# A change to a kernel

A Trainium2 kernel in raw Bass. Each change is traced through the code before it is run; then its result is given, and at the end why.

## The inputs

From the reference program:

~~~python
kernel_name = 'mk_gnn_preln_d2_gnn_r8_3ab9ff'
~~~

The reference program's inputs, by name, type and shape:

~~~text
x: float32 [12500, 64]
src: int32 [400000]
dst: int32 [400000]
edge_attr_64: float32 [400000, 64]
edge_weight: float32 [400000]
L0_gnn_W: float32 [64, 64]
L0_gnn_b: float32 [64]
L1_gnn_global_attr: float32 [512, 64]
L1_gnn_W1: float32 [192, 64]
L1_gnn_b1: float32 [64]
L1_gnn_W2: float32 [64, 64]
L1_gnn_b2: float32 [64]
L1_gnn_W3: float32 [64, 64]
L1_gnn_b3: float32 [64]
L1_gnn_g1: float32 [64]
L1_gnn_bt1: float32 [64]
L1_gnn_g2: float32 [64]
L1_gnn_bt2: float32 [64]
L1_gnn_g3: float32 [64]
L1_gnn_bt3: float32 [64]
~~~

## The kernel

This version passes the check below. Parts that the changes do not touch are left out, as marked.

~~~python
import concourse.bass as bass
from concourse import mybir
from contextlib import ExitStack
N = 12500
E = 400000
D = 64
P = 128
B = -(-N // P)
LAST = N - (B - 1) * P
NPAD = B * P
W = D + 1
T = 25
TT = E // P
CS = TT // T
# ... lines 15 to 22 stand in the diff
TA = 18
NT = (E - EG) // P
NB = NT // TA
SPAN = 7
KEY = SPAN * B
KH = KEY // 2
RA = TA * SPAN
NI = (NB - 2) // 2
UNIT = 1024
UT = UNIT // P
NU = -(-E // UNIT)
NP = 496
# ... lines 35 to 38 left out
GB = B // NG
GC = GB * D
GP = GB // 2
COLS = B // 2 * P
BAD = P - LAST
H0 = 4 * P
# ... lines 45 to 50 stand in the diff
    f32, bf16, f16, i32 = mybir.dt.float32, mybir.dt.bfloat16, mybir.dt.float16, mybir.dt.int32
    ALU, ACT, AX = mybir.AluOpType, mybir.ActivationFunctionType, mybir.AxisListType
    ds = bass.ds
    src_v = src.rearrange("(p t) -> p t", p=P)
    ea_v = ea.rearrange("(p t) d -> p (t d)", p=P)
    chunk_of = [a[0:EG].rearrange("(c t) -> c t", t=TG) for a in (src, dst, ew)]
    tile_v = [a[EG:E].rearrange("(t e) -> t e", e=P) for a in (src, dst, ew)]
    all_v = [a.rearrange("(c t) -> c t", t=T) for a in (src, dst, ew)]
    dst_chunks = dst[0:EG].rearrange("(c e) -> c e", e=P * TG)
    dst_batches = dst[EG:E].rearrange("(b e) -> b e", e=P * TA)
# ... lines 61 to 68 left out
    with ctx:
        def sb(name, shape, dt=f32):
            return ctx.enter_context(nc.sbuf_tensor(name, shape, dt))
        def sem(name):
            return ctx.enter_context(nc.semaphore(name))
        VT = sb("VT", [P, (B + 1) * P])
        AT = sb("AT", [P, (B + 1) * P])
        Hs = sb("Hs", [P, B * D])
# ... lines 77 to 90 stand in the diff
        ld = S1[:, EB:EB + LR * UT * W].rearrange("p (q t w) -> p q t w", q=LR, t=UT)
# ... lines 92 to 104 stand in the diff
        def pair_bufs(a):
            v = a.rearrange("p (k q n) -> p k q n", k=4, q=2)
# ... lines 107 to 112 stand in the diff
        seen = sb("seen", [P, KB], f16)
        digits = sb("digits", [2, KB], f16)
        digit_w = sb("digit_w", [2, P], f16)
        Xr = sb("Xr", [P, 2, KB])
        iota_r = sb("iota_r", [P, KB], f16)
        gsrc_i = sb("gsrc_i", [P, 2, T], i32)
        gdst_i = sb("gdst_i", [P, 2, T], i32)
        gew = sb("gew", [P, 2, T])
        drel = sb("drel", [P, T])
        prel = sb("prel", [P, 2, UT])
        iota_i = sb("iota_i", [P, P], i32)
        iota_f = sb("iota_f", [P, P])
        iota_b = sb("iota_b", [P, P], bf16)
# ... lines 126 to 128 left out
        pmod_i = sb("pmod_i", [P, 1], i32)
        pmod_f = sb("pmod_f", [P, 1])
        ident = sb("ident", [P, P])
        fold = sb("fold", [P, P])
        before = sb("before", [P, P])
# ... lines 134 to 142 stand in the diff
        beta_i = sb("beta_i", [1, NP], i32)
        tau_i = sb("tau_i", [1, NP], i32)
        mm_i = sb("mm_i", [P, 2], i32)
        mm_f = sb("mm_f", [P, 2])
        tmm_i = sb("tmm_i", [NB, 2, TA], i32)
# ... lines 148 to 170 left out
        iota_k = sb("iota_k", [P, KEY], f16)
        rown = sb("rown", [P, 1])
        roh = sb("roh", [P, P])
        MT_sb = sb("MT_sb", [D, RA])
# ... lines 175 to 192 stand in the diff
        gcol = sb("gcol", [D, 1])
        brow = sb("brow", [P, D])
        vecs = sb("vecs", [P, 9])
        Ws = sb("Ws", [P, P])
# ... lines 197 to 204 left out
        PS = ctx.enter_context(nc.psum_tensor("PS", [P, 8 * 512], f32))
        def bank(n, width, parts_n=P):
            return PS[0:parts_n, n * 512:n * 512 + width]
        A_ps = [[bank(2 * q + h, KH) for h in range(2)] for q in range(2)]
        rank_ps = bank(4, KB)
        MT_ps = bank(5, RA, D)
        small_ps = bank(6, 16)
        M_ps = PS[0:RA, 6 * 512 + 64:6 * 512 + 128]
# ... lines 213 to 220 stand in the diff
        win_ps = [bank(n, P, D) for n in (0, 1)]
        pair_ps = [bank(n, P, W) for n in (2, 3)]
        f_ps = bank(7, P, D)
        T_ps = [PS[:, j * P:(j + 1) * P] for j in range(GP)]
        T_all = PS[:, 0:GC]
        V_ps = [PS[:, 1024 + j * P:1024 + (j + 1) * P] for j in range(GP)]
        V_all = PS[:, 1024:1024 + GC]
        Z_ps = [bank(4, H0), bank(5, H1)]
        s_in = sem("x_loaded")
        s_src = sem("src_loaded")
        s_w = sem("weights_loaded")
        s_da = sem("dst_loaded")
# ... lines 233 to 243 stand in the diff
        s_cu = sem("pair_counts_summed")
        s_cc = sem("pair_masks_ready")
        s_bp2 = sem("pair_tables_product")
        s_pt = sem("pair_tables_ready")
# ... lines 248 to 253 left out
        s_es = [sem(f"edge_rows_loaded_{q}") for q in range(UB)]
        s_sc = [sem(f"edge_rows_scattered_{q}") for q in range(UB)]
        s_srcf = sem("src_column_ready")
# ... lines 257 to 284 left out
        s_gm = [sem("chunk_loaded_even"), sem("chunk_loaded_odd")]
        s_g = [sem("gathered_even"), sem("gathered_odd")]
        s_S = sem("chunk_one_hots_ready")
        s_wp = sem("chunk_product")
        s_wa = sem("chunk_added")
        s_ld = [sem(f"unit_loaded_{q}") for q in range(LR)]
        s_oh = sem("pair_one_hots_ready")
# ... lines 292 to 327 left out
        def _(sp):
            def load_rows(c, q):
                sp.dma_start(es[:, q, :, 0:D],
                             ea_v[:, ds(c * T * D, T * D)].rearrange("p (t d) -> p t d", d=D)).then_inc(s_es[q], 16)
# ... lines 332 to 335 left out
            def load_batch(b, q):
                sp.wait_ge(s_ak, b - 1)
                for n in range(3):
                    a = tile_v[n][ds(b * TA, TA), :]
                    sp.dma_start(arow_i[:, q, n, :], a.bitcast(i32) if n == 2 else a).then_inc(s_al[q], 16)
            def load_chunk(c, q):
# ... lines 342 to 349 stand in the diff
            for n, w in enumerate((w0, w1[0:D, :], w1[D:2 * D, :], w2, w3)):
                for o in (0, D):
                    sp.dma_start(Wd[o:o + D, n, o:o + D], w).then_inc(s_w, 16)
# ... lines 353 to 355 left out
                    for o in (0, D):
                        sp.dma_start(vecs[o:o + D, n:n + 1], v.rearrange("(d o) -> d o", o=1)).then_inc(s_w, 16)
                sp.dma_start(gcol[:, :], gattr[0:1, :].rearrange("o d -> d o")).then_inc(s_w, 16)
# ... lines 359 to 372 stand in the diff
                sp.dma_start(hv[:, i * GB:(i + 1) * GB, :],
                             Hs[:, i * GC:(i + 1) * GC].rearrange("p (b d) -> p b d", d=D)).then_inc(s_Ho[i % 2], 16)
                if i == 1:
                    sp.wait_ge(s_bs, 1)
                    sp.dma_start(base_d, base_f[0:CA, :]).then_inc(s_bso, 16)
                    sp.dma_start(basei_d, base_w[0:CA, :]).then_inc(s_bso, 16)
                    sp.wait_ge(s_bso, 32)
                    sp.dma_start(bases_i[:, :], basei_d.rearrange("(o c) f -> o (c f)", o=1)).then_inc(s_bl, 16)
                    with nc.allow_non_contiguous_dma(reason="one row for all partitions"):
                        sp.dma_start(bases[:, :], base_d.rearrange("(o c) f -> o (c f)", o=1).broadcast_to([P, 2 * CA])).then_inc(s_bl, 16)
            def refill(c, q, rounds):
                sp.wait_ge(s_sc[q], 16 * T * rounds)
# ... lines 385 to 397 left out
            def load_unit(p, q):
                r = sp.value_load(tau_i[0:1, ds(p, 1)], min_val=0, max_val=(NU - 1) * P)
                sp.dma_start(ld[:, q, :, :].rearrange("p t w -> p (t w)"), units_v[ds(r, P), :]).then_inc(s_ld[q], 16)
            def next_unit(p, q):
# ... lines 402 to 408 stand in the diff
            with sp.Fori(0, NL) as i:
                for j in range(PPC):
                    next_unit(2 * PPC * i + LR + j, j % LR)
# ... lines 412 to 415 left out
            def load_reciprocals(h):
                with nc.allow_non_contiguous_dma(reason="one row for 64 partitions"):
                    sp.dma_start(Hs[0:D, :], rec_d[:, h * COLS:(h + 1) * COLS].broadcast_to([D, COLS])).then_inc(s_rl, 16)
            for c in range(2 * NL + 2, CA):
                next_chunk(c, c % 2)
                if c == 2 * NL + 3:
                    sp.wait_ge(s_vt, 1)
                    sp.dma_start(cnt_d, VT[D:W, 0:NPAD]).then_inc(s_cs, 16)
# ... lines 424 to 435 left out
            sp.wait_ge(s_wa, CA + 2)
# ... lines 437 to 442 left out
            for i in range(NG):
                sp.wait_ge(s_o, i + 1)
                rows = o_rows[:, i % 2, :].rearrange("p (b d) -> p b d", d=D)
                nb = GB if i < NG - 1 else GB - 1
                sp.dma_start(o_v[:, i * GB:i * GB + nb, :], rows[:, 0:nb, :]).then_inc(s_out[i % 2], 16)
# ... lines 448 to 451 left out
        def _(pool):
            g = nc.gpsimd
            g.iota(iota_i[:, :], pattern=[[1, P]], base=0, channel_multiplier=0)
            g.iota(pid_i[:, :], pattern=[[0, 1]], base=0, channel_multiplier=1)
            g.iota(iotar_i.rearrange("p (b s) -> p b s", s=ST), pattern=[[1, B], [0, ST]], base=0, channel_multiplier=0)
            g.iota(iotak_i, pattern=[[1, KEY]], base=0, channel_multiplier=0)
# ... lines 458 to 463 stand in the diff
                pool.wait_ge(s_col, c + 1)
                pool.sem_inc(s_pace, 1)
                for t in range(T):
# ... lines 467 to 469 left out
            def gather(c, q, rounds):
                pool.wait_ge(s_gm[q], 48 * rounds)
                pool.wait_ge(s_wp, c + 1)
                pool.sem_inc(s_pace, 1)
                for t in range(TG):
                    pool.indirect_dma_start(
                        out=gat[:, q, t * D:(t + 1) * D], out_offset=None, in_=h_tab,
                        in_offset=bass.IndirectOffsetOnAxis(ap=gsrc_i[:, q, t:t + 1], axis=0)).then_inc(s_g[q], 16)
# ... lines 478 to 488 left out
            pool.wait_ge(s_wa, CA + 2)
# ... lines 490 to 498 left out
        def _(act):
            act.wait_ge(s_const, 1)
            def column(c, q, rounds):
                act.wait_ge(s_es[q], 16 * rounds)
                nc.scalar.copy(es[:, q, :, D], src_f[:, ds(c * T, T)]).then_inc(s_col, 1)
# ... lines 504 to 506 left out
            def deviation(n, q):
                act.wait_ge(s_var, n + 1)
                nc.scalar.activation(ln_r[:, q, :], ln_v[:, q, :], ACT.Sqrt, bias=eps_t[:, :], scale=1.0 / D).then_inc(s_std, 1)
# ... lines 510 to 515 stand in the diff
            square(0, xc1[:, 0, :], sq1[:, 0, :])
            for i in range(NG):
                if i + 1 < NG:
# ... lines 519 to 522 left out
            def tile_weights(b, k):
                for h in range(2):
                    act.wait_ge(s_ap, 2 * (TA * b + k) + h + 5)
                    nc.scalar.copy(A_out[:, h * (B // 2):(h + 1) * (B // 2), k * SPAN:(k + 1) * SPAN],
                                   A_ps[k % 2][h].rearrange("p (h d) -> p h d", d=SPAN)).then_inc(s_ke, 1)
            def batch_rows(b):
                act.wait_ge(s_Hd, b + 1)
                nc.scalar.copy(MT_sb[:, :], MT_ps).then_inc(s_MT, 1)
            def batch_columns(b):
                act.wait_ge(s_Mp, b + 1)
                nc.scalar.copy(M_sb[0:RA, :], M_ps).then_inc(s_Ms, 1)
# ... lines 534 to 566 left out
            for n in range(3):
# ... lines 568 to 575 left out
                nc.scalar.activation(sq_s[:, 0:COLS - BAD], Rl[:, 0:COLS - BAD], ACT.Square, bias=st[:, 2:3],
                                     accum_out=st[:, 3:4])
                nc.scalar.activation(sq_s[0:D, COLS - BAD:COLS], Rl[0:D, COLS - BAD:COLS], ACT.Square,
                                     bias=st[0:D, 2:3], accum_out=st[0:D, 4:5]).then_inc(s_dev, 1)
# ... lines 580 to 582 left out
        def _(dve):
            V = nc.vector
            def fence():
                V.drain()
# ... lines 587 to 599 left out
            V.drain().then_inc(s_zero, 1)
            dve.wait_ge(s_iota, 1)
            V.tensor_copy(iota_f[:, :], iota_i[:, :])
# ... lines 603 to 609 stand in the diff
            V.tensor_single_scalar(mod_i[:, :], iota_i[:, :], D - 1, ALU.bitwise_and)
            V.tensor_single_scalar(pmod_i[:, :], pid_i[:, :], D - 1, ALU.bitwise_and)
            fence()
            V.tensor_copy(mod_f, mod_i[:, :])
            V.tensor_copy(pmod_f[:, :], pmod_i[:, :])
            V.tensor_scalar(ident[:, :], iota_f[:, :], pid_f[:, :], None, ALU.is_equal)
            V.tensor_scalar(before[:, :], iota_f[:, :], pid_f[:, :], None, ALU.is_gt)
            V.tensor_scalar(before_h[:, :], iota_f[:, :], pid_f[:, :], None, ALU.is_gt)
            V.tensor_scalar(digit_w[:, :], ones[0:2, :], pid_f[0:2, :], None, ALU.mult)
# ... lines 619 to 624 stand in the diff
            fence()
            V.tensor_reduce(slot_of[:, :], slot_m, AX.X, ALU.add)
            V.drain().then_inc(s_const, 1)
            V.drain().then_inc(s_ap, 4)
            V.drain().then_inc(s_ke, 4)
            V.drain().then_inc(s_Hs, 1)
            V.drain().then_inc(s_wp, 2)
            V.drain().then_inc(s_wa, 2)
            V.drain().then_inc(s_pa, 2)
            V.drain().then_inc(s_fok, 1)
            V.drain().then_inc(s_fm, 1)
            def one_hots(k, n):
                V.tensor_tensor(O[:, n % 3, :].rearrange("p (b s) -> p b s", s=ST),
                                iota_r[:, :].rearrange("p (b s) -> p b s", s=ST),
                                hi_b[:, ds(k * ST, ST)].unsqueeze(1).broadcast_to([P, B, ST]),
                                ALU.is_equal).then_inc(s_O, 1)
            def rank(k, n, q, last=False):
                j = n % KS
                dve.wait_ge(s_L, k + 1)
                V.tensor_tensor(Xr[:, n % 2, :], O[:, n % 3, :], rank_ps, ALU.mult).then_inc(s_X, 1)
                if not last:
                    V.tensor_tensor(seen[:, :], seen[:, :], O[:, n % 3, :], ALU.add)
                    one_hots(k + 1, n + 1)
                fence()
                V.tensor_reduce(pos_f[:, j * ST:(j + 1) * ST], Xr[:, n % 2, :].rearrange("p (b s) -> p s b", s=ST), AX.X, ALU.add)
                if j == KS - 1:
# ... lines 651 to 694 stand in the diff
            V.scalar_tensor_tensor(out=digits[:, :], in0=dig_f[:, 0, :], scalar=pid_f[0:2, :], in1=dig_f[:, 1, :],
# ... lines 696 to 701 stand in the diff
            V.tensor_scalar(sti[:, 1:2], stf[:, 1:2], 1.0, None, ALU.subtract)
            fence()
            V.tensor_single_scalar(sti[:, 2:3], sti[:, 0:1], UNIT - 1, ALU.bitwise_and)
            V.tensor_single_scalar(sti[:, 1:2], sti[:, 1:2], 10, ALU.arith_shift_right)
# ... lines 706 to 715 left out
            V.tensor_tensor(stf[:, 6:7], stf[:, 6:7], stf[:, 2:3], ALU.mult)
            fence()
            V.tensor_tensor(stf[:, 3:4], stf[:, 3:4], stf[:, 2:3], ALU.mult)
            V.drain().then_inc(s_cn, 1)
            dve.wait_ge(s_cu, 1)
# ... lines 721 to 733 stand in the diff
            dve.wait_ge(s_da, 48)
            tiles_b = dst_rest.rearrange("b (t e) -> b t e", e=P)
            V.tensor_reduce(mm_i[0:CA, 0:1], dst_all, AX.X, ALU.min)
            V.tensor_reduce(mm_i[0:CA, 1:2], dst_all, AX.X, ALU.max)
            V.tensor_reduce(tmm_i[:, 0, :], tiles_b, AX.X, ALU.min)
# ... lines 739 to 758 left out
            V.drain().then_inc(s_bs, 1)
# ... lines 760 to 762 left out
            V.drain().then_inc(s_nw, 1)
            def mean_and_centre(xg, xc):
# ... lines 765 to 768 left out
                V.tensor_tensor(by_block(xc), by_block(xg), ln_m[:, :].unsqueeze(2).broadcast_to([P, GB, D]),
                                ALU.subtract).then_inc(s_xc, 1)
            def normalise(n, q, xc, sq, hg):
                dve.wait_ge(s_sq, n + 1)
                V.tensor_reduce(ln_v[:, q, :], by_block(sq), AX.X, ALU.add).then_inc(s_var, 1)
# ... lines 774 to 776 left out
                V.scalar_tensor_tensor(out=by_block(hg), in0=by_block(xc), scalar=0.0,
                                       in1=ln_q[:, :].unsqueeze(2).broadcast_to([P, GB, D]),
                                       op0=ALU.max, op1=ALU.mult).then_inc(s_h, 1)
            def table_rows(i):
                dve.wait_ge(s_Hp, i + 1)
                V.tensor_tensor(by_block(Hs[:, i * GC:(i + 1) * GC]), by_block(V_all),
                                brow[:, :].unsqueeze(1).broadcast_to([P, GB, D]), ALU.add).then_inc(s_Hs, 1)
# ... lines 784 to 796 left out
            V.tensor_tensor(bias[:, 0:1], small_ps[:, 1:2], vecs[:, 0:1], ALU.add).then_inc(s_b1, 1)
# ... lines 798 to 801 left out
            def keys(b, q, rounds):
                dve.wait_ge(s_al[q], 48 * rounds)
# ... lines 804 to 814 left out
                V.scalar_tensor_tensor(out=arow[:, 0, :], in0=ahl_i[:, 0, :], scalar=float(SPAN), in1=arow[:, 0, :],
                                       op0=ALU.mult, op1=ALU.add).then_inc(s_ak, 1)
# ... lines 817 to 840 left out
            def tiles(b, before=None):
                for k in range(TA):
                    dve.wait_ge(s_ap, 2 * (TA * b + k) + 2)
                    V.tensor_scalar(khot[:, k % 2, :], iota_k[:, :], acol[:, k:k + 1], None, ALU.is_equal)
                    for n in range(3):
                        last = V.tensor_scalar(wlo[:, k % 2, n, :], iota_b[:, :], acol[:, TA + k:TA + k + 1],
                                               aw_f[:, n, k:k + 1], ALU.is_equal, ALU.mult)
                    last.then_inc(s_kh, 1)
                    if k == 9:
                        if before is not None:
                            add_batch(before)
                        V.tensor_scalar(roh[0:RA, :], iota_f[0:RA, :], rown[0:RA, :], None, ALU.is_equal).then_inc(s_ro, 1)
# ... lines 853 to 879 left out
            for n in range(5, 10):
                rank(k + n, n + UB * KS, n // KS, n == 9)
            add_batch(NB - 1)
            dve.wait_ge(s_Hd, NB)
# ... lines 884 to 900 stand in the diff
                a = AT[0:D, ds(to, P)]
                V.tensor_tensor(a, a, win_ps[0], ALU.add)
                V.drain().then_inc(s_wa, 1)
            def add_chunk_odd(c):
                to = dve.value_load(bases_i[0:1, ds(2 * c, 1)], min_val=0, max_val=N - 1)
                dve.wait_ge(s_wp, c + 3)
                a = AT[0:D, ds(to, P)]
                V.tensor_tensor(a, a, win_ps[1], ALU.add)
                V.drain().then_inc(s_wa, 1)
            def pair(p, j, rounds):
                q = j % LR
# ... lines 912 to 920 stand in the diff
                a = VT[0:W, ds(to, P)]
                V.tensor_tensor(a, a, pair_ps[j % 2], ALU.add)
                V.drain().then_inc(s_pa, 1)
# ... lines 924 to 936 left out
            for q in range(1, LR):
                dve.wait_ge(s_ld[q], 16 * NP // LR)
            V.drain().then_inc(s_vt, 1)
            for c in range(2 * NL + 1, CA):
                (add_chunk_odd if c % 2 == 0 else add_chunk)(c - 1)
                chunk(c, c % 2, c // 2 + 1)
                if c == 2 * NL + 2:
# ... lines 944 to 948 left out
                    V.tensor_tensor(cnt_s[:, :], cnt_s[:, :], node_f[:, :], ALU.mult).then_inc(s_rc, 1)
                if c in (2 * NL + 4, 2 * NL + 6):
# ... lines 951 to 953 left out
                    V.tensor_tensor(v, v, Hs[0:D, :], ALU.mult).then_inc(s_ve, 1)
                if c == 2 * NL + 6:
                    fence()
                    V.memset(X2[:, (B - 1) * D:B * D], 0.0)
                    V.drain().then_inc(s_zero, 1)
            add_chunk(CA - 1)
            extra = dve.value_load(nf_i[0:1, 0:1], min_val=0, max_val=CS)
            with dve.If(extra > 0), dve.Fori(0, extra) as i:
                dve.wait_ge(s_fl, 48 * i + 48)
                dve.wait_ge(s_fd, 16 * T * i + 16 * T)
                rows = xgat.rearrange("p (t d) -> p t d", d=D)
# ... lines 965 to 967 left out
                with dve.Fori(0, B) as j:
                    dve.wait_ge(s_fm, i * B + j + 1)
                    V.tensor_tensor(Sx.rearrange("p (t i) -> p t i", i=P), iota_f[:, :].unsqueeze(1).broadcast_to([P, T, P]),
                                    drel[:, :].unsqueeze(2).broadcast_to([P, T, P]), ALU.is_equal).then_inc(s_fs, 1)
# ... lines 972 to 976 left out
                V.drain().then_inc(s_fok, 1)
            V.drain().then_inc(s_rest, 1)
# ... lines 979 to 992 left out
            for n in range(3):
# ... lines 994 to 996 left out
                V.tensor_reduce(st[:, 0:1], Rl, AX.X, ALU.add).then_inc(s_sum, 1)
                dve.wait_ge(s_tot, n + 1)
                V.tensor_scalar(st[:, 1:2], small_ps[:, 2:3], 1.0 / N, None, ALU.mult)
                V.tensor_scalar(st[:, 2:3], small_ps[:, 2:3], -1.0 / N, None, ALU.mult).then_inc(s_mean, 1)
                dve.wait_ge(s_dev, n + 1)
                V.tensor_tensor(st[:, 5:6], st[:, 3:4], st[:, 4:5], ALU.add).then_inc(s_vp, 1)
# ... lines 1003 to 1011 left out
                V.tensor_tensor(st[:, 11:12], vecs[:, 6 + n:7 + n], st[:, 10:11], ALU.subtract).then_inc(s_bn, 1)
                if n < 2:
                    V.tensor_scalar(Ws[:, :], Wd[:, 3 + n, :], st[:, 9:10], None, ALU.mult)
                    dve.wait_ge(s_bp, n + 1)
                    V.tensor_tensor(bias[:, n + 1:n + 2], small_ps[:, 4:5], vecs[:, n + 1:n + 2], ALU.add).then_inc(s_wr, 1)
            fence()
            for i in range(NG):
                V.tensor_scalar(hg2[:, i % 2, :], Rl[:, i * GC:(i + 1) * GC], st[:, 9:10], st[:, 11:12],
                                ALU.mult, ALU.add).then_inc(s_y, 1)
# ... lines 1021 to 1023 left out
                V.tensor_tensor(o_rows[:, i % 2, :], X2[:, i * GC:(i + 1) * GC], T_all, ALU.add).then_inc(s_o, 1)
        @block.tensor
        def _(pe):
            mm = nc.tensor.matmul
            pe.wait_ge(s_const, 1)
            def transpose_h(hg):
                for j in range(GP):
                    last = nc.tensor.transpose(T_ps[j], hg[:, j * P:(j + 1) * P], ident[:, :])
                return last
            def table_product(i):
# ... lines 1034 to 1037 left out
                for j in range(GP):
                    last = mm(V_ps[j], hT1[:, 0, j * P:(j + 1) * P], Wd[:, 0, :], start=True, stop=True)
                last.then_inc(s_Hp, 1)
            def rank_product(k, n):
                pe.wait_ge(s_O, k + 1)
                mm(rank_ps, digit_w[:, :], digits[:, :], start=True, stop=False)
                mm(rank_ps, ones_h[:, :], seen[:, :], start=False, stop=False)
                mm(rank_ps, before_h[:, :], O[:, n % 3, :], start=False, stop=True).then_inc(s_L, 1)
# ... lines 1046 to 1063 stand in the diff
            mm(beta_ps, ones[0:B, :], c1, start=True, stop=True)
            mm(dup_ps, ones[0:B, :], c2, start=True, stop=True).then_inc(s_bp2, 1)
            pe.wait_ge(s_w, 16 * 33)
            for i in range(NG):
# ... lines 1068 to 1070 left out
            mm(small_ps[:, 1:2], w1c[:, :], gcol[:, :], start=True, stop=True).then_inc(s_cum, 1)
            def transposed(b):
                pe.wait_ge(s_ak, b + 1)
                mm(ab_ps, tile_of[:, :], abase[:, :], start=True, stop=True)
                for n in range(3):
                    last = nc.tensor.transpose(aT_ps[:, n * TA:(n + 1) * TA], arow[:, n, :], ident[0:TA, 0:TA])
                last.then_inc(s_at, 1)
            def batch_columns(b):
                pe.wait_ge(s_MT, b + 1)
                mm(M_ps, MT_sb[:, :], ident[0:D, 0:D], start=True, stop=True).then_inc(s_Mp, 1)
            def batch_sum(b):
                pe.wait_ge(s_ro, b + 1)
                pe.wait_ge(s_Ms, b + 1)
                mm(aw_ps, M_sb[0:RA, :], roh[0:RA, :], start=True, stop=True).then_inc(s_aw, 1)
            def tiles(b, before=None):
                for k in range(TA):
                    pe.wait_ge(s_kh, TA * b + k + 1)
                    for h in range(2):
                        pe.wait_ge(s_ke, 2 * (TA * b + k) + h + 1)
                        for n in range(3):
                            last = mm(A_ps[k % 2][h], wlo[:, k % 2, n, :], khot[:, k % 2, h * KH:(h + 1) * KH],
                                      start=(n == 0), stop=(n == 2))
                        last.then_inc(s_ap, 1)
# ... lines 1094 to 1097 left out
            def batch_rows(b, h0, h1):
                if h0 == 0:
                    pe.wait_ge(s_ke, 2 * TA * b + 2 * TA + 4)
                for h in range(h0, h1):
                    last = mm(MT_ps, Hs[:, h * D:(h + 1) * D], A[:, h * RA:(h + 1) * RA], start=(h == 0), stop=(h == B - 1))
                if h1 == B:
                    last.then_inc(s_Hd, 1)
# ... lines 1105 to 1122 left out
                tiles(2 * i + 2, 2 * i + 1)
            k = UB * KS * NI + UB * KS
            rows_and_ranks(NB - 2, NB - 1, k, 0, 5)
            tiles(NB - 1, NB - 2)
# ... lines 1127 to 1134 stand in the diff
                              start=(t == 0), stop=(t == TG - 1))
                last.then_inc(s_wp, 1)
            def pair(p, j):
                pe.wait_ge(s_oh, p + 1)
                pe.wait_ge(s_pa, p + 1)
                for t in range(UT):
# ... lines 1141 to 1156 stand in the diff
                    pe.wait_ge(s_fs, i * B + j + 1)
                    for t in range(T):
                        last = mm(f_ps, xgat[:, t * D:(t + 1) * D], Sx[:, t * P:(t + 1) * P], start=(t == 0), stop=(t == T - 1))
                    last.then_inc(s_fm, 1)
            pe.wait_ge(s_rest, 1)
            def node_sums(i):
                for b in range(GB):
                    last = nc.tensor.transpose(V_all[:, b * D:(b + 1) * D], AT[0:D, (i * GB + b) * P:(i * GB + b + 1) * P],
                                               ident[0:D, 0:D])
                last.then_inc(s_at2, 1)
            def first_layer(i):
# ... lines 1168 to 1174 left out
                for h, (j0, j1) in enumerate(((0, H0 // P), (H0 // P, GP))):
# ... lines 1176 to 1180 left out
                    mm(z, Wo[:, :], ve[:, j0:j1, 1, :], start=False, stop=True).then_inc(s_z, 1)
# ... lines 1182 to 1185 left out
            for n in range(3):
                if n:
                    pe.wait_ge(s_wr, n)
                    for i in range(NG):
                        for h in range(2):
                            pe.wait_ge(s_r, 2 * NG * n + 2 * i + h - 1)
                            mm(Z_ps[h], Ws[:, :], Rl[:, i * GC + h * H0:i * GC + H0 + h * H1], start=True, stop=True).then_inc(s_z, 1)
                pe.wait_ge(s_sum, n + 1)
                mm(small_ps[:, 2:3], fold[:, :], st[:, 0:1], start=True, stop=True).then_inc(s_tot, 1)
                pe.wait_ge(s_vp, n + 1)
                mm(small_ps[:, 3:4], fold[:, :], st[:, 5:6], start=True, stop=True).then_inc(s_vtot, 1)
                if n < 2:
                    pe.wait_ge(s_bn, n + 1)
                    mm(small_ps[:, 4:5], Wd[:, 3 + n, :], st[:, 11:12], start=True, stop=True).then_inc(s_bp, 1)
# ... lines 1200 to 1219 left out
~~~

## The check

Each version is built for the chip and then run in the instruction-level simulator with its race detector on. The run must end, and the outputs must be finite and agree with the reference within bounds. A version can fail by a data race, a semaphore race, a deadlock, NaN or inf, wrong values, a read of memory that it has not written, or a refusal by the build. The simulator fills memory that was never written with NaN and refuses most reads of bytes that still belong to an earlier tile. The race detector takes semaphore waits and drains, with what follows from them, as order. Queue order serves between TensorE's matmuls and transposes, except in the row-tile case below; on another engine it does not order a compute instruction's write after an earlier compute instruction's read, whatever the distance. It also counts as data races, when nothing orders them, two engines on one PSUM bank and 32-partition quadrant, reads included; two matmuls from different row tiles of one tiling mode into one bank and quadrant; and two Pool instructions in which different Q7 cores both read or both write the same 16 partitions, the cores being counted from each operand's start partition. A wait on an engine's compute instruction covers its earlier compute instructions. Most reads of SBUF or PSUM bytes last written under another tensor's name are refused, padding included.

## Change 1, to the kernel above

~~~diff
--- before.py
+++ after.py
@@ -15,8 +15,15 @@
 ST = 5
 KS = T // ST
 KB = ST * B
-SU = TT // ST
 UB = 3
+HU = 7
+HV = 16
+HT = 15
+HP = -(-TT // HT) * HT
+HG = 42 * HT
+HS = -(-HP // HG)
+HR = HU * HT
+HC = HV * HT
 TG = 17
 CA = 97
 EG = CA * P * TG
@@ -45,6 +52,7 @@
 H1 = GC - H0
 OUTSIDE = 16384.0
 EPS = 1e-5
+assert HU * HV >= B and HT % ST == 0
 assert CS * T == TT and TT * P == E and EG + NB * TA * P == E and RA <= P and NB % 2 == 0
 assert UB * (NI + 1) + 2 == CS and NP >= NU + B - 1 and 2 * NL < CA and NP == 2 * NL * PPC + LR
 def gnn_kernel(nc, x, src, dst, ea, ew, w0, b0, gattr, w1, b1, w2, b2, w3, b3, g1, bt1, g2, bt2, g3, bt3, out):
@@ -77,14 +85,15 @@
         S1 = sb("S1", [P, 9600])
         A = VT[:, 0:B * RA]
         A_out = A.rearrange("p (h r) -> p h r", r=RA)
-        X1 = AT[:, 0:B * D]
+        X1 = Hs
         X2 = Hs
-        dst_all = AT[0:CA, B * D:B * D + P * TG].bitcast(i32)
-        dst_rest = AT[0:NB, B * D + P * TG:B * D + P * TG + P * TA].bitcast(i32)
+        DB = (HU + HV) * HG // 2
+        dst_all = AT[0:CA, DB:DB + P * TG].bitcast(i32)
+        dst_rest = AT[0:NB, DB + P * TG:DB + P * TG + P * TA].bitcast(i32)
         src_i = S1[:, 0:TT].bitcast(i32)
         src_f = S1[:, 0:TT]
-        hi_b = S1[:, TT:TT + 1563].bitcast(bf16)[:, 0:TT]
-        EB = TT + 1563
+        EB = TT + HP // 2 + 1
+        hi_b = S1[:, TT:EB].bitcast(bf16)[:, 0:HP]
         es = S1[:, EB:EB + UB * T * W].rearrange("p (q t w) -> p q t w", q=UB, t=T)
         gat = S1[:, 0:2 * TG * D].rearrange("p (q n) -> p q n", q=2)
         S_oh = S1[:, 2 * TG * D:2 * TG * D + TG * P]
@@ -92,13 +101,17 @@
         poh = S1[:, EB + LR * UT * W:EB + LR * UT * W + 2 * UNIT].rearrange("p (q n) -> p q n", q=2)
         xgat = S1[:, 0:T * D]
         Sx = S1[:, T * D:T * D + T * P]
-        junk = VT[:, 0:1565].bitcast(bf16).rearrange("p (n u) -> p n u", n=5)
-        hi_h = VT[:, 1600:1600 + 1563].bitcast(bf16)[:, 0:TT].rearrange("p (s u) -> p s u", s=ST)
-        hi_i = VT[:, 3200:3200 + TT].bitcast(i32)
-        hist = VT[:, 6400:6400 + KB]
-        zrow = VT[0:NU * P - E // UT, 10400:10400 + UT * W]
-        c1 = VT[0:B, 11000:11000 + NP]
-        c2 = VT[0:B, 11500:11500 + NP]
+        iotap_f = AT[0:B, 11726:11726 + NP]
+        cmask = AT[0:HR, 12230:12230 + HC]
+        dig_f = VT[0:2, DB:DB + 2 * KB].rearrange("p (k n) -> p k n", k=2)
+        hots_u = [a[:, 0:HU * HG // 2].bitcast(bf16).rearrange("p (g k t) -> p g k t", k=HU, t=HT) for a in (VT, AT)]
+        hots_v = [a[:, HU * HG // 2:DB].bitcast(bf16).rearrange("p (g k t) -> p g k t", k=HV, t=HT) for a in (VT, AT)]
+        v_i = AT[:, DB:DB + TT].bitcast(i32)
+        hi_i = VT[:, DB:DB + TT].bitcast(i32)
+        v_b = VT[:, DB + TT:DB + TT + HP // 2 + 1].bitcast(bf16)[:, 0:HP]
+        zrow = VT[0:NU * P - E // UT, 12100:12100 + UT * W]
+        c1 = VT[0:B, 0:NP]
+        c2 = VT[0:B, 1000:1000 + NP]
         Rl = AT[:, 0:COLS]
         sq_s = AT[:, COLS:2 * COLS]
         o_rows = VT[:, 0:2 * GC].rearrange("p (q n) -> p q n", q=2)
@@ -107,6 +120,15 @@
             return v[:, 0], v[:, 1], v[:, 2], v[:, 3]
         hg1, xc1, sq1, hT1 = pair_bufs(VT[:, 3200:3200 + 8 * GC])
         hg2, xc2, sq2, hT2 = pair_bufs(S1[:, 0:8 * GC])
+        csum = sb("csum", [HR, HV * ST])
+        sel_u = sb("sel_u", [HR, HU])
+        row_u = sb("row_u", [P, 2])
+        cntT = sb("cntT", [HV * ST, HU])
+        tot_u = sb("tot_u", [HU, 2])
+        off_u = sb("off_u", [HU, HV * ST])
+        pick = sb("pick", [HU, HU, 2])
+        orow = sb("orow", [1, (B + 1) * ST])
+        nrow = sb("nrow", [1, B])
         sidx = sb("sidx", [P, UB, T], i32)
         pos_f = sb("pos_f", [P, T])
         O = sb("O", [P, 3, KB], f16)
@@ -134,9 +156,7 @@
         before_h = sb("before_h", [P, P], f16)
         ones_h = sb("ones_h", [P, P], f16)
         ones = sb("ones", [P, P])
-        nt = sb("nt", [B, ST])
         nbk = sb("nbk", [B, 1])
-        off = sb("off", [B, ST])
         sti = sb("sti", [B, 3], i32)
         stf = sb("stf", [B, 8])
         bases2 = sb("bases2", [P, NP])
@@ -175,18 +195,21 @@
         M_sb = sb("M_sb", [P, D])
         tile_of = sb("tile_of", [TA, RA])
         slot_of = sb("slot_of", [P, 1])
-        iotak_i = VT[:, 7000:7000 + KEY].bitcast(i32)
-        iotar_i = VT[:, 7700:7700 + KB].bitcast(i32)
-        iotap_i = VT[:, 8200:8200 + NP].bitcast(i32)
-        iotap_f = VT[:, 8700:8700 + NP]
-        node_i = VT[:, 9200:9200 + B].bitcast(i32)
-        tio_i = VT[0:TA, 9300:9300 + RA].bitcast(i32)
-        slot_i = VT[:, 9500:9500 + RA].bitcast(i32)
-        slot_f = VT[:, 9700:9700 + RA]
-        slot_m = VT[:, 9900:9900 + RA]
-        mod_f = VT[:, 10100:10100 + P]
-        dig_i = VT[0:2, 11000:11000 + 2 * KB].rearrange("p (k n) -> p k n", k=2).bitcast(i32)
-        dig_f = VT[0:2, 5000:5000 + 2 * KB].rearrange("p (k n) -> p k n", k=2)
+        iotak_i = S1[:, EB:EB + KEY].bitcast(i32)
+        iotar_i = S1[:, EB + 700:EB + 700 + KB].bitcast(i32)
+        iotap_i = S1[:, EB + 1200:EB + 1200 + NP].bitcast(i32)
+        node_i = S1[:, EB + 1700:EB + 1700 + B].bitcast(i32)
+        tio_i = S1[0:TA, EB + 1800:EB + 1800 + RA].bitcast(i32)
+        slot_i = S1[:, EB + 2000:EB + 2000 + RA].bitcast(i32)
+        slot_f = S1[:, EB + 2200:EB + 2200 + RA]
+        slot_m = S1[:, EB + 2400:EB + 2400 + RA]
+        mod_f = S1[:, EB + 2600:EB + 2600 + P]
+        rt_i = S1[:, EB + 2800:EB + 2800 + 2 * HR].rearrange("p (k n) -> p k n", k=2).bitcast(i32)
+        rt_f = S1[:, EB + 3050:EB + 3050 + 2 * HR].rearrange("p (k n) -> p k n", k=2)
+        ct_i = S1[:, EB + 3300:EB + 3300 + HC].bitcast(i32)
+        cmul = S1[0:HR, EB + 3600:EB + 3600 + HC]
+        dig_i = Xr[0:2, 0, :].bitcast(i32)
+        dig_h = Xr[0:2, 1, :].bitcast(i32)
         Wd = sb("Wd", [P, 5, P])
         Wo = sb("Wo", [D, P])
         w1c = sb("w1c", [D, P])
@@ -213,8 +236,13 @@
         aT_ps = PS[:, 6 * 512 + 384:6 * 512 + 384 + 3 * TA]
         ab_ps = PS[0:RA, 6 * 512 + 440:6 * 512 + 441]
         aw_ps = bank(7, P, D)
-        nt_ps = PS[0:B, 5 * 512:5 * 512 + ST]
-        st_ps = PS[0:B, 5 * 512 + 8:5 * 512 + 9]
+        cnt_ps = bank(5, HC, HR)
+        cntT_ps = bank(6, HU, HV * ST)
+        ex_ps = bank(7, HV * ST, HU)
+        tot_ps = PS[0:HU, 7 * 512 + 100:7 * 512 + 101]
+        rb_ps = PS[0:HU, 7 * 512 + 102:7 * 512 + 103]
+        row_ps = bank(4, (B + 1) * ST, 2)
+        st_ps = PS[0:B, 6 * 512 + 20:6 * 512 + 22]
         cum_ps = PS[0:B, 6 * 512 + 16:6 * 512 + 17]
         beta_ps = bank(5, NP)
         dup_ps = bank(7, NP)
@@ -233,11 +261,20 @@
         s_zero = sem("zeros_ready")
         s_iota = sem("iotas_ready")
         s_const = sem("constants_ready")
-        s_hist = sem("histogram_ready")
-        s_nt = sem("bucket_counts_product")
-        s_nb = sem("bucket_counts_ready")
+        s_hi = sem("buckets_ready")
+        s_hb = sem("buckets_narrowed")
+        s_vb = sem("low_buckets_narrowed")
+        s_hot = sem("digit_one_hots_ready")
+        s_hp = sem("digit_one_hots_counted")
+        s_cs2 = sem("streams_summed")
+        s_ct = sem("digit_counts_product")
+        s_ctT = sem("digit_counts_ready")
+        s_ex = sem("row_prefixes_product")
+        s_tu = sem("row_totals_ready")
+        s_rb = sem("row_bases_product")
+        s_ou = sem("row_offsets_ready")
+        s_nr = sem("bucket_counts_ready")
         s_st = sem("bucket_starts_product")
-        s_off = sem("offsets_ready")
         s_ob = sem("offsets_broadcast")
         s_dig = sem("offset_digits_ready")
         s_cn = sem("pair_counts_ready")
@@ -342,8 +379,6 @@
                 for to, a in zip((gsrc_i, gdst_i, gew), chunk_of):
                     sp.dma_start(to[:, q, 0:TG], a[ds(c * P, P), :]).then_inc(s_gm[q], 16)
             sp.dma_start(src_i, src_v).then_inc(s_src, 16)
-            for q in range(UB):
-                load_rows(q, q)
             sp.wait_ge(s_zero, 1)
             sp.dma_start(units_v[E // UT:NU * P, :], zrow).then_inc(s_da, 16)
             load_x(X1)
@@ -359,14 +394,18 @@
             for o in (0, D):
                 sp.dma_start(w1c[:, o:o + D], w1[2 * D:3 * D, :]).then_inc(s_w, 16)
             sp.dma_start(brow[:, :], b0.rearrange("(o d) -> o d", o=1).broadcast_to([P, D])).then_inc(s_w, 16)
-            sp.dma_start(dst_all, dst_chunks).then_inc(s_da, 16)
-            sp.dma_start(dst_rest, dst_batches).then_inc(s_da, 16)
+            sp.wait_ge(s_const, 1)
+            for q in range(UB):
+                load_rows(q, q)
             load_chunk(0, 0)
             load_chunk(1, 1)
             for b in range(2):
                 for n in range(3):
                     a = tile_v[n][b * TA:(b + 1) * TA, :]
                     sp.dma_start(arow_i[:, b, n, :], a.bitcast(i32) if n == 2 else a).then_inc(s_al[b], 16)
+            sp.wait_ge(s_vb, 1)
+            sp.dma_start(dst_all, dst_chunks).then_inc(s_da, 16)
+            sp.dma_start(dst_rest, dst_batches).then_inc(s_da, 16)
             hv = h_tab.rearrange("(b p) d -> p b d", p=P)
             for i in range(NG):
                 sp.wait_ge(s_Hs, i + 2)
@@ -402,7 +441,7 @@
                 sp.wait_ge(s_pp, p - LR + 1)
                 load_unit(p, q)
             def next_chunk(c, q):
-                sp.wait_ge(s_S, c - 1)
+                sp.wait_ge(s_wp, c + 1)
                 load_chunk(c, q)
             for p in range(LR):
                 load_unit(p, p)
@@ -458,6 +497,9 @@
             g.iota(iotap_i, pattern=[[1, NP]], base=0, channel_multiplier=0)
             g.iota(node_i, pattern=[[1, B]], base=1, channel_multiplier=B)
             g.iota(tio_i.rearrange("p (t d) -> p t d", d=SPAN), pattern=[[1, TA], [0, SPAN]], base=0, channel_multiplier=0)
+            g.iota(rt_i[:, 0, :], pattern=[[1, HU], [0, HT]], base=0, channel_multiplier=0)
+            g.iota(rt_i[:, 1, :], pattern=[[0, HU], [1, HT]], base=0, channel_multiplier=0)
+            g.iota(ct_i, pattern=[[0, HV], [1, HT]], base=0, channel_multiplier=0)
             g.iota(slot_i, pattern=[[0, TA], [1, SPAN]], base=0, channel_multiplier=0).then_inc(s_iota, 1)
             def scatter(c, q):
                 pool.wait_ge(s_pos, c + 1)
@@ -510,6 +552,8 @@
             def transposed_h(n, hT):
                 act.wait_ge(s_hTp, n + 1)
                 nc.scalar.copy(hT, T_all).then_inc(s_hTs, 1)
+            act.wait_ge(s_hi, 1)
+            nc.scalar.copy(hi_b[:, 0:TT], hi_i).then_inc(s_hb, 1)
             act.wait_ge(s_srcf, 1)
             for q in range(UB):
                 column(q, q, 1)
@@ -603,7 +647,12 @@
             V.tensor_copy(iota_b[:, :], iota_i[:, :])
             V.tensor_copy(iota_r[:, :], iotar_i)
             V.tensor_copy(iota_k[:, :], iotak_i)
-            V.tensor_copy(iotap_f, iotap_i)
+            V.tensor_copy(iotap_f, iotap_i[0:B, :])
+            V.tensor_copy(rt_f, rt_i)
+            V.memset(hots_u[0][:, :, 0, :], 1.0)
+            V.memset(hots_u[1][:, :, 0, :], 1.0)
+            V.memset(hi_b[:, TT:HP], -1.0)
+            V.memset(v_b[:, TT:HP], -1.0)
             V.tensor_copy(node_f[:, :], node_i)
             V.tensor_copy(pid_f[:, :], pid_i[:, :])
             V.tensor_copy(slot_f, slot_i)
@@ -619,6 +668,16 @@
             V.tensor_scalar(tile_of[:, :], tio_i, pid_f[0:TA, :], None, ALU.is_equal)
             V.tensor_scalar(slot_m, iota_f[:, 0:RA], pid_f[:, :], None, ALU.is_equal)
             fence()
+            V.tensor_copy(pick[:, :, :], ident[0:HU, 0:HU].unsqueeze(2).broadcast_to([HU, HU, 2]))
+            V.tensor_tensor(rt_f, rt_f, slot_m[:, 0:HR].unsqueeze(1).broadcast_to([P, 2, HR]), ALU.mult)
+            fence()
+            V.tensor_reduce(row_u[:, :], rt_f, AX.X, ALU.add)
+            fence()
+            V.tensor_scalar(cmask, ct_i[0:HR, :], row_u[0:HR, 1:2], None, ALU.is_equal)
+            V.tensor_scalar(sel_u[:, :], iota_f[0:HR, 1:HU + 1], row_u[0:HR, 0:1], None, ALU.is_equal)
+            fence()
+            V.scalar_tensor_tensor(out=sel_u[:, :], in0=iota_f[0:HR, 0:HU], scalar=row_u[0:HR, 0:1], in1=sel_u[:, :],
+                                   op0=ALU.is_equal, op1=ALU.subtract)
             V.tensor_scalar(digit_w[:, :], digit_w[:, :], -2047.0, 2048.0, ALU.mult, ALU.add)
             V.tensor_scalar(fold[:, :], mod_f, pmod_f[:, :], None, ALU.is_equal)
             V.tensor_tensor(slot_m, slot_m, slot_f, ALU.mult)
@@ -651,44 +710,48 @@
                     fence()
                     return V.tensor_copy(sidx[:, q, :], pos_f[:, :]).then_inc(s_pos, 1)
             dve.wait_ge(s_src, 16)
-            V.tensor_single_scalar(hi_i, src_i, 7, ALU.arith_shift_right)
-            fence()
-            V.tensor_copy(hi_b, hi_i)
-            V.tensor_copy(hi_h, hi_i.rearrange("p (u s) -> p s u", s=ST))
-            V.tensor_scalar(src_f, src_i, 1.0, None, ALU.add)
-            V.drain().then_inc(s_srcf, 1)
-            n = 0
-            for s in range(ST):
-                for b in range(B):
-                    V.tensor_scalar(junk[:, n % 5, 0:SU], hi_h[:, s, :], float(b), None, ALU.is_equal, ALU.add,
-                                    accum_out=hist[:, s * B + b:s * B + b + 1])
-                    n += 1
-                    if n % 5 == 0:
-                        fence()
-            V.drain().then_inc(s_hist, 1)
+            V.tensor_single_scalar(hi_i, src_i, 7, ALU.arith_shift_right).then_inc(s_hi, 1)
+            V.tensor_scalar(v_i, src_i, 7, HV - 1, ALU.arith_shift_right, ALU.bitwise_and)
+            fence()
+            V.tensor_copy(v_b[:, 0:TT], v_i)
+            V.drain().then_inc(s_vb, 1)
+            dve.wait_ge(s_hb, 1)
+            for i in range(HS):
+                t0, t1 = i * HG, min(HP, (i + 1) * HG)
+                n = (t1 - t0) // HT
+                hi_g = hi_b[:, t0:t1].rearrange("p (g t) -> p g t", t=HT)
+                v_g = v_b[:, t0:t1].rearrange("p (g t) -> p g t", t=HT)
+                if i >= 2:
+                    dve.wait_ge(s_hp, i - 1)
+                for u in range(1, HU):
+                    V.tensor_scalar(hots_u[i % 2][:, 0:n, u, :], hi_g, HV * u - 0.5, None, ALU.is_ge)
+                for v in range(HV):
+                    last = V.tensor_scalar(hots_v[i % 2][:, 0:n, v, :], v_g, float(v), None, ALU.is_equal)
+                last.then_inc(s_hot, 1)
+            V.tensor_scalar(src_f, src_i, 1.0, None, ALU.add).then_inc(s_srcf, 1)
             one_hots(0, 0)
-            dve.wait_ge(s_nt, 1)
-            V.tensor_copy(nt[:, :], nt_ps)
-            V.tensor_reduce(nbk[:, :], nt_ps, AX.X, ALU.add)
-            V.drain().then_inc(s_nb, 1)
-            dve.wait_ge(s_st, 1)
-            V.tensor_copy(off[:, 0:1], st_ps)
-            V.tensor_copy(stf[:, 0:1], st_ps)
-            V.tensor_copy(sti[:, 0:1], st_ps)
-            for s in range(1, ST):
-                fence()
-                V.tensor_tensor(off[:, s:s + 1], off[:, s - 1:s], nt[:, s - 1:s], ALU.add)
-            fence()
-            V.tensor_tensor(Xr[0:B, 0, :].rearrange("p (b s) -> p b s", s=ST),
-                            ident[0:B, 0:B].unsqueeze(2).broadcast_to([B, B, ST]),
-                            off[:, :].unsqueeze(1).broadcast_to([B, B, ST]), ALU.mult).then_inc(s_off, 1)
+            dve.wait_ge(s_hp, HS)
+            V.tensor_tensor(cmul, cnt_ps, cmask, ALU.mult)
+            fence()
+            V.tensor_reduce(csum[:, :].rearrange("p (v s) -> p v s", s=ST),
+                            cmul.rearrange("p (v r s) -> p v s r", v=HV, s=ST), AX.X, ALU.add).then_inc(s_cs2, 1)
+            dve.wait_ge(s_ct, 1)
+            V.tensor_copy(cntT[:, :], cntT_ps).then_inc(s_ctT, 1)
+            dve.wait_ge(s_ex, 1)
+            V.tensor_copy(tot_u[:, 0:1], tot_ps).then_inc(s_tu, 1)
+            dve.wait_ge(s_rb, 1)
+            V.tensor_copy(tot_u[:, 1:2], rb_ps)
+            fence()
+            V.tensor_scalar(off_u[:, :], ex_ps, tot_u[:, 1:2], None, ALU.add).then_inc(s_ou, 1)
             dve.wait_ge(s_ob, 1)
-            V.tensor_copy(dig_i[:, 0, :], rank_ps[0:2, :])
-            fence()
-            V.tensor_single_scalar(dig_i[:, 1, :], dig_i[:, 0, :], 11, ALU.arith_shift_right)
-            V.tensor_single_scalar(dig_i[:, 0, :], dig_i[:, 0, :], 2047, ALU.bitwise_and)
-            fence()
-            V.tensor_copy(dig_f[:, :, :], dig_i[:, :, :])
+            V.tensor_copy(dig_i, row_ps[:, 0:KB])
+            V.tensor_copy(orow[:, :], row_ps[0:1, :])
+            fence()
+            V.tensor_single_scalar(dig_h, dig_i, 11, ALU.arith_shift_right)
+            V.tensor_single_scalar(dig_i, dig_i, 2047, ALU.bitwise_and)
+            fence()
+            V.tensor_copy(dig_f[:, 1, :], dig_h)
+            V.tensor_copy(dig_f[:, 0, :], dig_i)
             fence()
             V.tensor_tensor(dig_f[:, 0, :], dig_f[:, 0, :], dig_f[:, 1, :], ALU.subtract)
             fence()
@@ -696,6 +759,13 @@
                                    op0=ALU.mult, op1=ALU.add).then_inc(s_dig, 1)
             for n in range(UB * KS):
                 rank(n, n, n // KS)
+            starts = orow[:, :].rearrange("p (b s) -> p b s", s=ST)[:, :, 0]
+            V.tensor_tensor(nrow[:, :], starts[:, 1:B + 1], starts[:, 0:B], ALU.subtract).then_inc(s_nr, 1)
+            dve.wait_ge(s_st, 1)
+            V.tensor_copy(stf[:, 0:1], st_ps[:, 0:1])
+            V.tensor_copy(sti[:, 0:1], st_ps[:, 0:1])
+            V.tensor_copy(nbk[:, :], st_ps[:, 1:2])
+            fence()
             V.tensor_tensor(stf[:, 1:2], stf[:, 0:1], nbk[:, :], ALU.add)
             V.tensor_scalar(stf[:, 2:3], nbk[:, :], 0.5, None, ALU.is_gt)
             fence()
@@ -721,13 +791,13 @@
             V.tensor_copy(stf[:, 4:5], cum_ps)
             V.tensor_tensor(stf[:, 7:8], cum_ps, stf[:, 3:4], ALU.add)
             fence()
-            V.tensor_scalar(c1, iotap_f[0:B, :], stf[:, 7:8], None, ALU.is_ge)
-            V.tensor_scalar(c2, iotap_f[0:B, :], stf[:, 4:5], stf[:, 6:7], ALU.is_ge, ALU.mult)
+            V.tensor_scalar(c1, iotap_f, stf[:, 7:8], None, ALU.is_ge)
+            V.tensor_scalar(c2, iotap_f, stf[:, 4:5], stf[:, 6:7], ALU.is_ge, ALU.mult)
             V.drain().then_inc(s_cc, 1)
             dve.wait_ge(s_bp2, 1)
             V.tensor_scalar(bases2[:, :], beta_ps, float(P), 1.0, ALU.mult, ALU.add)
             V.tensor_scalar(beta_i[:, :], beta_ps[0:1, :], float(P), None, ALU.mult)
-            V.tensor_tensor(iotap_f, iotap_f, dup_ps, ALU.subtract)
+            V.tensor_tensor(iotap_f[0:1, :], iotap_f[0:1, :], dup_ps[0:1, :], ALU.subtract)
             fence()
             V.tensor_scalar(tau_i[:, :], iotap_f[0:1, :], float(NU - 1), float(P), ALU.min, ALU.mult)
             V.drain().then_inc(s_pt, 1)
@@ -884,17 +954,16 @@
             V.memset(VT[0:W, :], 0.0)
             fence()
             def chunk(c, q, rounds):
-                dve.wait_ge(s_g[q], 16 * TG * rounds)
-                rows = gat[:, q, :].rearrange("p (t d) -> p t d", d=D)
+                dve.wait_ge(s_gm[q], 48 * rounds)
                 V.tensor_copy(drel[:, 0:TG], gdst_i[:, q, 0:TG])
-                V.tensor_tensor(rows, rows, gew[:, q, 0:TG].unsqueeze(2).broadcast_to([P, TG, D]), ALU.mult)
                 fence()
                 V.tensor_scalar(drel[:, 0:TG], drel[:, 0:TG], bases[:, ds(2 * c, 1)], outs[:, :], ALU.subtract, ALU.add)
                 fence()
                 dve.wait_ge(s_wp, c + 2)
-                V.tensor_tensor(S_oh.rearrange("p (t i) -> p t i", i=P),
-                                iota_f[:, :].unsqueeze(1).broadcast_to([P, TG, P]),
-                                drel[:, 0:TG].unsqueeze(2).broadcast_to([P, TG, P]), ALU.is_equal).then_inc(s_S, 1)
+                for t in range(TG):
+                    last = V.tensor_scalar(S_oh[:, t * P:(t + 1) * P], iota_b[:, :], drel[:, t:t + 1], gew[:, q, t:t + 1],
+                                           ALU.is_equal, ALU.mult)
+                last.then_inc(s_S, 1)
             def add_chunk(c):
                 to = dve.value_load(bases_i[0:1, ds(2 * c, 1)], min_val=0, max_val=N - 1)
                 dve.wait_ge(s_wp, c + 3)
@@ -912,9 +981,9 @@
                 dve.wait_ge(s_ld[q], 16 * rounds)
                 V.tensor_scalar(prel[:, j % 2, :], ld[:, q, :, D], bases2[:, ds(p, 1)], None, ALU.subtract)
                 fence()
-                V.tensor_tensor(poh[:, j % 2, :].rearrange("p (t i) -> p t i", i=P),
-                                iota_f[:, :].unsqueeze(1).broadcast_to([P, UT, P]),
-                                prel[:, j % 2, :].unsqueeze(2).broadcast_to([P, UT, P]), ALU.is_equal).then_inc(s_oh, 1)
+                for t in range(UT):
+                    last = V.tensor_scalar(poh[:, j % 2, t * P:(t + 1) * P], iota_b[:, :], prel[:, j % 2, t:t + 1], None, ALU.is_equal)
+                last.then_inc(s_oh, 1)
             def add_pair(p, j):
                 to = dve.value_load(beta_i[0:1, ds(p, 1)], min_val=0, max_val=NPAD)
                 dve.wait_ge(s_pp, p + 1)
@@ -1046,18 +1115,33 @@
             def rank(k, n):
                 pe.wait_ge(s_X, k + 1)
                 rank_product(k + 1, n + 1)
-            pe.wait_ge(s_hist, 1)
-            for s in range(ST):
-                last = mm(nt_ps[:, s:s + 1], hist[:, s * B:(s + 1) * B], ones[:, 0:1], start=True, stop=True)
-            last.then_inc(s_nt, 1)
-            pe.wait_ge(s_nb, 1)
-            mm(st_ps, before[0:B, 0:B], nbk[:, :], start=True, stop=True).then_inc(s_st, 1)
-            pe.wait_ge(s_off, 1)
-            mm(rank_ps, ones[0:B, :], Xr[0:B, 0, :], start=True, stop=True).then_inc(s_ob, 1)
+            for i in range(HS):
+                pe.wait_ge(s_hot, i + 1)
+                groups = (min(HP, (i + 1) * HG) - i * HG) // HT
+                for g in range(groups):
+                    last = mm(cnt_ps, hots_u[i % 2][:, g, :, :].rearrange("p k t -> p (k t)"),
+                              hots_v[i % 2][:, g, :, :].rearrange("p k t -> p (k t)"),
+                              start=(i == 0 and g == 0), stop=(i == HS - 1 and g == groups - 1))
+                last.then_inc(s_hp, 1)
+            pe.wait_ge(s_cs2, 1)
+            mm(cntT_ps, csum[:, :], sel_u[:, :], start=True, stop=True).then_inc(s_ct, 1)
+            pe.wait_ge(s_ctT, 1)
+            mm(ex_ps, cntT[:, :], before[0:HV * ST, 0:HV * ST], start=True, stop=True)
+            mm(tot_ps, cntT[:, :], ones[0:HV * ST, 0:1], start=True, stop=True).then_inc(s_ex, 1)
+            pe.wait_ge(s_tu, 1)
+            mm(rb_ps, before[0:HU, 0:HU], tot_u[:, 0:1], start=True, stop=True).then_inc(s_rb, 1)
+            pe.wait_ge(s_ou, 1)
+            for u in range(HU):
+                w = min(HV * ST, (B + 1) * ST - u * HV * ST)
+                last = mm(row_ps[:, u * HV * ST:u * HV * ST + w], pick[:, u, :], off_u[:, 0:w], start=True, stop=True)
+            last.then_inc(s_ob, 1)
             pe.wait_ge(s_dig, 1)
             rank_product(0, 0)
             for n in range(UB * KS):
                 rank(n, n)
+            pe.wait_ge(s_nr, 1)
+            mm(st_ps[:, 0:1], orow[:, :].rearrange("p (b s) -> p b s", s=ST)[:, 0:B, 0], ones[0:1, 0:1], start=True, stop=True)
+            mm(st_ps[:, 1:2], nrow[:, :], ones[0:1, 0:1], start=True, stop=True).then_inc(s_st, 1)
             pe.wait_ge(s_cn, 1)
             mm(cum_ps, before[0:B, 0:B], stf[:, 3:4], start=True, stop=True).then_inc(s_cu, 1)
             pe.wait_ge(s_cc, 1)
@@ -1127,8 +1211,9 @@
             rows_and_ranks(NB - 1, None, k, 5, 10, last=True)
             batch_columns(NB - 1)
             batch_sum(NB - 1)
-            def window(c, q):
+            def window(c, q, rounds):
                 pe.wait_ge(s_S, c + 1)
+                pe.wait_ge(s_g[q], 16 * TG * rounds)
                 pe.wait_ge(s_wa, c + 1)
                 for t in range(TG):
                     last = mm(win_ps[q], gat[:, q, t * D:(t + 1) * D], S_oh[:, t * P:(t + 1) * P],
@@ -1141,16 +1226,16 @@
                     last = mm(pair_ps[j % 2], ld[:, j % LR, t, :], poh[:, j % 2, t * P:(t + 1) * P],
                               start=(t == 0), stop=(t == UT - 1))
                 last.then_inc(s_pp, 1)
-            window(0, 0)
+            window(0, 0, 1)
             pair(0, 0)
             with pe.Fori(0, NL) as i:
                 for j in range(2 * PPC):
                     pair(2 * PPC * i + j + 1, j + 1)
                     if j == PPC - 1:
-                        window(2 * i + 1, 1)
-                window(2 * i + 2, 0)
+                        window(2 * i + 1, 1, i + 1)
+                window(2 * i + 2, 0, i + 2)
             for c in range(2 * NL + 1, CA):
-                window(c, c % 2)
+                window(c, c % 2, c // 2 + 1)
             extra = pe.value_load(nf_i[0:1, 0:1], min_val=0, max_val=CS)
             with pe.If(extra > 0), pe.Fori(0, extra) as i:
                 with pe.Fori(0, B) as j:
~~~

### Trace

**Step 1. Hunks in order.**
- Constants: `SU` goes. HU=7, HV=16, HT=15, HP=3135, HG=630, HS=5, HR=105 and HC=240 come in, with an assert.
- Views: `X1` moves from AT to Hs. DB=7245 places `dst_all` and `dst_rest`. `hi_b` becomes S1[3125:4693], so EB=4693.
- One-hots `hots_u`, `hots_v` in VT and AT, with `v_i`, `v_b` and `cmask`; `hi_i`, `iotap_f`, `dig_f`, `c1`, `c2`, `zrow` relocated.
- Small new tensors `csum`, `sel_u`, `row_u`, `cntT`, `tot_u`, `off_u`, `pick`, `orow`, `nrow`; `nt` and `off` removed.
- Iota scratch, `slot_*`, `mod_f`, `rt_*`, `ct_i` and `cmul` go into S1 from EB on.
- PSUM banks 4, 5, 6 and 7 get new views; new semaphores `s_hi` to `s_nr`.
- SP: the first three `load_rows` now follow `s_const`; the dst loads follow `s_vb`; `next_chunk` waits on `s_wp`.
- Pool: three more iotas. ScalarE: copy into `hi_b`.
- DVE: new constants, one-hot counting, prefix chain, pair tables on row 0; chunk and pair one-hots by `tensor_scalar`.
- PE: count matmuls, prefix products; `window` waits on `s_g`.

**Step 2. Extents in VT and AT.** A `hots_u` view is 2205 words, i.e. 4410 bf16 = 42·7·15. A `hots_v` view is 5040 words, 10080 bf16 = 42·16·15. They end at 7245. In AT, `v_i` is 7245:10370, `dst_all` 7245:9421, `dst_rest` 9421:11725, `iotap_f` 11726:12222, `cmask` 12230:12470; the tensor has 99·128 = 12672 words. In VT, `hi_i` is 7245:10370, `v_b` 10370:11938, `zrow` 12100:12620. Everything fits. `dst_all` lands on `v_i`, and `sp.wait_ge(s_vb, 1)` follows the drain after `v_b` was copied, so that reuse is ordered.

**Step 3. X1 in Hs.** Block i of X1 is read by the centring code on DVE, and `table_rows(i)` overwrites Hs block i behind `dve.wait_ge(s_Hp, i + 1)`. That product descends from the `s_h` increment of the same block, issued after its X1 reads. No conflict appears in the printed lines.

**Step 4. Extents in S1 from EB.** `iotak_i` occupies EB+0:686, `iotar_i` 700:1190, `iotap_i` 1200:1696, `node_i` 1700:1798, `tio_i` 1800:1926, `slot_i` 2000:2126, `slot_f` 2200:2326, `slot_m` 2400:2526, `mod_f` 2600:2728, `rt_i` 2800:3010, `rt_f` 3050:3260, `ct_i` 3300:3540, `cmul` 3600:3840.
The kept line `es = S1[:, EB:EB + UB * T * W]` covers EB+0:4875, because 3·25·65 = 4875. Buffer q=0 is 0:1625, q=1 is 1625:3250, q=2 is 3250:4875. All the scratch therefore lies inside `es`. Does each scratch use end before the row loads start?

**Step 5. Scratch used before `s_const`.** SP now does `sp.wait_ge(s_const, 1)` and then `for q in range(UB): load_rows(q, q)`. The iotas are read before `V.drain().then_inc(s_const, 1)`; `slot_m`, `rt_f`, `mod_f` and `ct_i` are last read before it too (`tensor_reduce(slot_of...)`, `cmask`, `fold`). Those pieces close with that drain.

**Step 6. `cmul`.** Its uses come much later on DVE:
`dve.wait_ge(s_hp, HS)`, `V.tensor_tensor(cmul, cnt_ps, cmask, ALU.mult)`, fence, then the `tensor_reduce` that reads `cmul` and increments `s_cs2`. This is after `s_const`, so the reasoning of step 5 does not cover it.
The DMA is `load_rows(2, 2)`, which writes `es[:, 2, :, 0:D]` on all 128 partitions with completion on `s_es[2]`. Offset 3600 is 350 words into q=2: t=5, w=25. The range 3600:3840 takes t=5 from w=25 up to t=9, w=5. Columns 0:64 of those slots are DMA targets on partitions 0:105.
What could order the two? DVE waits on `s_src`, `s_hb` and `s_hp` before this write. `s_hb` comes from ScalarE's copy after `s_hi`, `s_hp` from PE after `s_hot`; printed waits on those paths never name `s_es[2]`. In the other direction SP issues the load at `s_const` without knowing of `s_cs2`. The Trainium skill's DMA page says that only the full completion increment means the data has landed, so the issue time proves nothing. The write of `cmul`, and its read, are unordered with that DMA.

**Step 7. ScalarE on the same buffer.** `column(2, 2, 1)` writes `es[:, 2, :, D]` after `s_srcf` and `s_es[2]`. For t=5 the word is 3250+325+64 = 3639, also inside `cmul`. `s_srcf` is incremented before DVE reaches `cmul`, with nothing later holding ScalarE off. A second unordered pair. If the rows have landed first, `cmul` replaces edge attributes before scatter 2, which waits for `s_pos`; values would suffer as well.

**Step 8. Counting code.** Trips i=0..3 have 42 groups, i=4 has (3135−2520)/15 = 41. Trip 2 waits `s_hp` ≥ 1, trip 4 waits ≥ 3: the matching buffer's matmuls are complete. Stationary width is 105, moving width 240, one bank. Padding −1 matches no v. `sel_u` is (u==row)−(u+1==row), turning cumulative `is_ge` streams into digit counts. Operands are legal; the bf16 tensors are in SBUF.

**Step 9. Offset digits.** `dig_h` reads `dig_i`, then the next instruction rewrites `dig_i` in place without a fence. Under the stated rule for DVE that is another suspicious write after read. It falls in the same class and comes later than `cmul`, so it does not alter the forecast.

**Step 10. Chunk phase.** `next_chunk(c)` waits `s_wp` ≥ c+1, which with the initial 2 means window c−2 is done; that window waited on `s_S` and `s_g`, so `gew`, `gdst_i` and `gsrc_i` are free. Window trips use rounds 1, then i+1 and i+2, matching one gather per parity. DVE no longer waits on `s_g` before writing `S_oh` at S1[2176:4352], over `src_f` words that ScalarE's late columns read. Whether ScalarE's last column precedes its last `batch_columns` stands in omitted lines, so this stays open.

**Step 11. Weighing.** No build refusal or cycle emerged. The `cmul` overlap is met first and depends on no hidden line: DVE's write touches bytes of S1 that the DMA writes, and others that ScalarE writes, with no semaphore path from DVE's write to either. The race detector should report it before any output comparison. Forecast: a data race.

Verdict before the run: it fails with a data race (chance of passing: 4 in 100).

### Result

The version failed with a data race.

~~~text
RaceCondition: Single-core race (core 0)
WRITE(S1) without proper synchronization with prior op WRITE(S1) that updates edge_rows_loaded_2 to 16, but this WRITE only waited on edge_rows_loaded_2 >= 0. The prior op is SDMA packets on HWDGE queue of SP (qSPDynamicHW) engines 0,1,2,3,4,5,6,7,8,9,10,11,12,13,14,15 (#39 on engine 0).
Prior Instruction I-93 :  SP DMACopy out=[dt.float32@S1_set+7943:[[9600, 128], [65, 25], [1, 64]]] in=[dt.float32@in_edge_attr_64_set+3200:[[200000, 128], [64, 25], [1, 64]]] queue=qSPDynamicHW mode=Copy oob_is_err=True cce_op=AluOpType.bypass single_packet=False ant_dge_precooked=True  update:S[edge_rows_loaded_2]+=16
Current Instruction I-2407 : DVE TensorTensor wait:S[digit_one_hots_counted]>=5 out=[dt.float32@S1_set+8293:[[9600, 105], [1, 240]]] in=[dt.float32@PS_set+2560:[[4096, 105], [1, 240]], dt.float32@AT_set+12230:[[12672, 105], [1, 240]]] op=AluOpType.mult 
~~~

## Trying a fix

Step 6 found it: I-2407, the DVE write at S1+8293 (EB+3600), meets I-93, `load_rows(2, 2)` at S1+7943, whose `edge_rows_loaded_2` DVE never awaits. `cmul` needs bytes outside `es`; counted one-hot words of VT serve. Steps 9 and 10 are ordered too.

~~~diff
--- before.py
+++ after.py
@@ -208,5 +208,5 @@
         rt_f = S1[:, EB + 3050:EB + 3050 + 2 * HR].rearrange("p (k n) -> p k n", k=2)
         ct_i = S1[:, EB + 3300:EB + 3300 + HC].bitcast(i32)
-        cmul = S1[0:HR, EB + 3600:EB + 3600 + HC]
+        cmul = VT[0:HR, 1600:1600 + HC]
         dig_i = Xr[0:2, 0, :].bitcast(i32)
         dig_h = Xr[0:2, 1, :].bitcast(i32)
@@ -749,4 +749,5 @@
             fence()
             V.tensor_single_scalar(dig_h, dig_i, 11, ALU.arith_shift_right)
+            fence()
             V.tensor_single_scalar(dig_i, dig_i, 2047, ALU.bitwise_and)
             fence()
@@ -952,4 +953,5 @@
             add_batch(NB - 1)
             dve.wait_ge(s_Hd, NB)
+            dve.wait_ge(s_col, CS)
             V.memset(VT[0:W, :], 0.0)
             fence()
~~~

VT words 1600:1840 held one-hots whose matmuls `s_hp` >= 5 covers, and they miss `c1`, `c2` and `dig_f`. That removes both the DMA and the ScalarE overlap. The `s_col` wait expects 125 columns; earlier, `s_g` likely implied them, so a deadlock is unlikely. The fence only adds order. The remaining risk is a second fault that the first stopped the run from reaching, in omitted waits or in the late chunk phase. Chance of passing: 77 in 100.

The patched version passed the check.

The run confirms that moving `cmul` cures the fault; the patched version was not run on a chip. The fence and the `s_col` wait come after the `cmul` write, so they have no part in that cure. Whether the `s_col` wait is needed rests on left-out lines. "likely implied them" guesses at left-out lines.

## Why change 1 failed

The check decides: only semaphore waits and drains, with what follows from them, order a DMA's write against DVE's. Neither the issue of the load nor the textual distance counts. Before the change nothing needed such order here: the count scratch, `hist`, lay in VT, the iota scratch lay there too, and `cmul` did not exist.

A chip would be harmed (not run). If the rows land first, the product replaces edge attributes on partitions 0 to 104, which scatter 2 sends out after `s_pos`. If they land late, they can corrupt `cmul` before its reduction.

The trace in hindsight. Step 6 decided it, with the exact pair reported. Step 7's ScalarE pair follows from the same overlap but is not named by the message; moving `cmul` removes it.

Step 9 is false where it says that the in-place rewrite of `dig_i` "falls in the same class". The kernel before the change shifts `dig_i[:, 0, :]` into `dig_i[:, 1, :]` and then masks `dig_i[:, 0, :]` in place with no fence between, and it passed, so the check does not report this pair.

Step 10 left `S_oh` over `src_f` open on omitted lines. The patched version waits for `s_col` first, so its pass does not show whether those lines alone give the order. Step 3 also rested partly on omitted centring lines. Recounted extents in steps 2, 4, 6 and 8 agree.

To carry over. When scratch views are moved into a region shared with DMA buffers and the loads are delayed behind one semaphore, check each view's last use against that semaphore; a view first written after it needs its own order or other bytes.
